# A change to a kernel

A Trainium2 kernel in raw Bass. Each change is traced through the code before it is run; then its result is given, and at the end why.

## The inputs

From the reference program:

~~~python
kernel_name = 'mk_flamingo_gated_d1_seqx_r8_a2ba96'
~~~

The reference program's inputs, by name, type and shape:

~~~text
x: float32 [4, 256, 256]
ctx_1024: float32 [4, 256, 128]
fside_BxSx2_0: float32 [4, 256, 2]
g_xattn: float32 [1]
g_ffn: float32 [1]
L0_xattn_Wq: float32 [256, 256]
L0_xattn_Wkv: float32 [128, 512]
L0_xattn_Wout: float32 [256, 256]
L0_xattn_bout: float32 [256]
L0_ffn_sw1: float32 [2, 256, 176]
L0_ffn_sb1: float32 [2, 176]
L0_ffn_sw2: float32 [2, 176, 256]
L0_ffn_sb2: float32 [2, 256]
L0_ffn_rw1: float32 [32, 256, 176]
L0_ffn_rb1: float32 [32, 176]
L0_ffn_rw2: float32 [32, 176, 256]
L0_ffn_rb2: float32 [32, 256]
L0_ffn_router_w: float32 [256, 32]
L0_ffn_router_b: float32 [32]
~~~

## The kernel

This version passes the check below. Parts that the changes do not touch are left out, as marked.

~~~python
from contextlib import ExitStack
import numpy as np
import concourse.bass as bass
from concourse import mybir
ALU = mybir.AluOpType
ACT = mybir.ActivationFunctionType
AX = mybir.AxisListType
F32 = mybir.dt.float32
F32R = mybir.dt.float32r
BF16 = mybir.dt.bfloat16
P = 128
WARM_UP, WARM_START = 7, 2
BANK = 512
def gated_cross_attention_moe(
    nc, x, ctx, pos, g_xattn, g_ffn, wq, wkv, wout, bout,
    sw1, sb1, sw2, sb2, rw1, rb1, rw2, rb2, router_w, router_b, out,
):
    B, N, D = x.shape
    C = ctx.shape[2]
    HD = 8
    H = D // HD
    NT = B * N // P
    TB = N // P
    KD = D // P
    GH = 4
    HR = P // GH
    NG = H // GH
    GROUPS = B * NG
    PAIRS = GROUPS // 2
    SLOT = HR // 2
    TOK = B * N
    HALF = TOK // 2
    SCALE = float(1.0 / np.sqrt(np.float32(HD)))
    EPS = 1e-5
    NS, _, HID = sw1.shape
    NE = rw1.shape[0]
    TOPK = 6
    UNUSED, TAKEN = float(np.float32(-3.0e38)), float(np.float32(3.0e38))
    RT = NE * HID // P
    assert RT * P == NE * HID and HALF == BANK and C == P
    SFULL, SREST = divmod(NS * HID, P)
    SHT = SFULL + 1
    TILES = SHT + RT
    RING, AHEAD = 4, 2
    SB_ROW = RT
    R_MAX = 3 * HD
    with ExitStack() as keep:
        def sb(name, shape, dt=F32, where=keep):
            return where.enter_context(nc.sbuf_tensor(name, shape, dt))
        def sem(name):
            return keep.enter_context(nc.semaphore(name))
# ... lines 52 to 54 left out
        ident = sb("ident", [P, P])
# ... lines 56 to 73 left out
        attn = sb("attn", [P, NT, D])
# ... lines 75 to 77 left out
        def sa(name, shape, dt=F32):
            return sb(name, shape, dt, early)
# ... lines 80 to 94 left out
        Vx = sa("Vx", [P, NT, H, HR])
        QK = [sa(f"QK{i}", [P, 2, N], F32R) for i in range(RING)]
        QT = [sa(f"QT{i}", [P, N], F32R) for i in range(2)]
        nmax = [sa(f"nmax{i}", [P, TB, GH]) for i in range(2)]
        probs = [sa(f"probs{i}", [P, TB, GH, N]) for i in range(2)]
        oT = [sa(f"oT{i}", [P, N]) for i in range(2)]
        rden = [sa(f"rden{i}", [P, TB, 2, GH]) for i in range(2)]
        Vpairs = Vx[:, :, :, :].rearrange("p n (m s h) r -> p n m s h r", s=2, h=GH)
        attnT = [Vx[:, n].rearrange("p h r -> p (h r)")[:, 0:TB * D].rearrange("p (t k q) -> p t k q", t=TB, k=KD)
                 for n in (0, 3)]
# ... lines 105 to 112 left out
        G = [sb(f"G{i}", [P, TOK]) for i in range(3)]
# ... lines 114 to 130 left out
        gd = nc.dram_tensor("gates_by_expert", [NE, TOK], F32, kind="Internal").ap()
        yT = xT32
        res = attn
        psum = keep.enter_context(nc.psum_tensor("psum", [P, 8, BANK], F32))
        banks = [psum[:, i, :] for i in range(8)]
# ... lines 136 to 152 left out
        t_mm, t_ok, s_mm, s_max, mhi_ok, m_ok, t2_mm, q2_ok, st_mm, exp_ok, pv_mm, o_ok, ot_mm, rd_ok, norm_ok = (
            sem(n) for n in ("t_mm", "t_ok", "s_mm", "s_max", "mhi_ok", "m_ok", "t2_mm", "q2_ok",
                             "st_mm", "exp_ok", "pv_mm", "o_ok", "ot_mm", "rd_ok", "norm_ok"))
        aT_mm, aT_ok, pj_mm, xn2_ok, x2T_mm, x2T_ok, rt_mm, lg_ok, pj_ok, xb_ok = (
            sem(n) for n in ("aT_mm", "aT_ok", "pj_mm", "xn2_ok", "x2T_mm", "x2T_ok", "rt_mm", "lg_ok", "pj_ok", "xb_ok"))
# ... lines 158 to 168 left out
        yT_ok = [sem(f"yT_ok{half}") for half in range(2)]
        A_CT, A_XT, A_Q, A_B1 = banks[0:2], banks[6:8], banks[0:2], banks[7]
        A_KV = [psum[:, 2:4, :], psum[:, 4:6, :]]
        S_BANK, ST_BANK, O_BANK, T_BANK, T2_BANK = banks[0:2], banks[2:5], banks[5], banks[6], banks[7]
        C_AT, C_PJ = T2_BANK, [[T2_BANK, T2_BANK] for b in range(B - 1)] + [[T2_BANK, T_BANK]]
        C_XT, C_RTT, C_RT = [banks[2], banks[3], banks[4], T_BANK], banks[1], banks[2]
        Y_BANK = banks[0:4]
        H_BANK, GT_BANK = banks[4:8], banks[6:8]
        E_BANK = banks[4:8]
        ATTN_STEPS = [NG * (b + 1) + 4 for b in range(B - 1)]
        PROJ_STEPS = {NG * (b + 1) + 6 + 2 * t: (b, t) for b in range(B - 1) for t in range(TB)}
        SCORE_HEADS = [(n + GH // 2) % GH for n in range(GH)]
        xf = x.rearrange("b (t p) d -> p (b t) d", p=P)
        of = out.rearrange("b (t p) d -> p (b t) d", p=P)
        def rows_to_partitions(v, n):
            return v.partition_broadcast(n)
        block = keep.enter_context(nc.Block())
        @block.sync
        def _(sp):
            cf = ctx.rearrange("b (t p) c -> p (b t) c", p=P)
            def load_rows(b):
                sp.dma_start(x_sb[:, TB * b:TB * b + TB, :], xf[:, TB * b:TB * b + TB, :]).then_inc(x_ld[b], 16)
            def load_context(b):
                sp.dma_start(ctx_sb[:, TB * b:TB * b + TB, :], cf[:, TB * b:TB * b + TB, :]).then_inc(ctx_ld[b], 16)
# ... lines 193 to 222 left out
            sp.dma_start(w2s[0:SREST, SFULL, :], sflat2[SFULL * P:NS * HID, :]).then_inc(ws_ld, 16)
            sp.wait_ge(norm_ok, PAIRS)
            w1v = rw1.rearrange("e (k p) h -> p k e h", p=P)
            w1d = w1[:, :, :].rearrange("p k (e h) -> p k e h", h=HID)
            w2v = rw2.rearrange("e h n -> (e h) n").rearrange("(t p) n -> p t n", p=P)
            def load_weights(c):
                e0, e1 = c * NE // 2, (c + 1) * NE // 2
                for k in range(KD):
                    sp.dma_start(w1d[:, k, e0:e1, :], w1v[:, k, e0:e1, :]).then_inc(w_ld[c], 16)
                t0, t1 = c * RT // 2, (c + 1) * RT // 2
                sp.dma_start(w2[:, t0:t1, :], w2v[:, t0:t1, :]).then_inc(w_ld[c], 16)
# ... lines 234 to 239 left out
            for r in range(RT):
                if r == len(G):
                    load_weights(1)
                if r >= len(G):
                    sp.wait_ge(hu_ok, 2 * (r - len(G)) + 2)
                first = r * P // HID
                cut = (first + 1) * HID - r * P
# ... lines 247 to 250 left out
                for a, z, e in parts:
                    sp.dma_start(G[r % len(G)][a:z, :],
                                 rows_to_partitions(gd[e, :], z - a)).then_inc(g_ld[r % len(G)], 16)
            for b in range(B):
                sp.wait_ge(res_ok, b + 1)
# ... lines 256 to 260 left out
            def then(ins):
                steps[0] += 1
                ins.then_inc(pool_step, 1)
                pool.wait_ge(pool_step, steps[0])
# ... lines 265 to 272 left out
            def inverse_root(n, tiles):
                pool.wait_ge(var_ok, n)
                pool.tensor_tensor(rough[:, tiles], veps[:, tiles], halves[:, tiles], ALU.pow).then_inc(root_ok, 1)
# ... lines 276 to 291 left out
            def residual_with_bias(n):
                if n == 0:
                    pool.wait_ge(act_step, 2)
                    pool.wait_ge(out_w_ld, 64)
                    then(pool.tensor_scalar(bout_sb[:, :], bout_sb[:, :], gx[:, 0:1], None, ALU.mult))
                    pool.wait_ge(xn_ok, NT)
                pool.tensor_tensor(x_sb[:, n, :], x_sb[:, n, :], bout_sb[:, :], ALU.add).then_inc(xb_ok, 1)
            def shared_weights(t):
                if t == 0:
                    pool.wait_ge(ws_ld, 16 * (KD + 2))
                rows = P if t < SFULL else SREST
                src1 = w1s[:, :, P * t:P * t + rows]
                src2 = w2s[0:rows, t, :]
                pool.tensor_copy(w1h[t][:, :, 0:rows], src1).then_inc(ws_hi, 1)
                pool.tensor_copy(w2h[t][0:rows, :], src2).then_inc(ws_hi, 1)
                pool.wait_ge(ws_hi, 2 * t + 2)
                pool.tensor_tensor(w1l[t][:, :, 0:rows], src1, w1h[t][:, :, 0:rows], ALU.subtract).then_inc(ws_ok, 1)
                pool.tensor_tensor(w2l[t][0:rows, :], src2, w2h[t][0:rows, :], ALU.subtract).then_inc(ws_ok, 1)
# ... lines 310 to 313 left out
            def shared_low_part(u):
                t, half = u // 2, u % 2
                rows = P if t < SFULL else SREST
                cols = slice(half * HALF, (half + 1) * HALF)
                pool.wait_ge(hh_ok, u + 1)
                pool.tensor_tensor(hl[t % 2][0:rows, cols], hr[half][0:rows, :], hh[t % 2][0:rows, cols],
                                   ALU.subtract).then_inc(hl_ok, 1)
# ... lines 321 to 353 left out
        def _(act):
            act.dma_start(pos_sb[:, :, :], pos.rearrange("b (t p) a -> p (b t) a", p=P)).then_inc(pos_ld, 16)
            def context(b):
                act.wait_ge(cT_mm, b + 1)
                act.activation(ctxT[:, TB * b:TB * b + TB, :],
                               A_CT[b % 2][:, (b // 2) * TB * P:(b // 2 + 1) * TB * P].rearrange("p (t q) -> p t q", q=P),
                               ACT.Copy).then_inc(cT_ok, 1)
            def normalise_rows(b, dst, done):
                for t in range(TB):
                    n = TB * b + t
                    act.activation(dst[:, t, :], x_sb[:, n, :], ACT.Identity, bias=shift[:, n:n + 1],
                                   scale=rstd[:, n:n + 1]).then_inc(done, 1)
            def evacuate(b):
                act.wait_ge(xT_mm, b + 1)
                act.activation(xnT[:, b], A_XT[b % 2].rearrange("p (t k q) -> p t k q", t=TB, k=KD), ACT.Copy).then_inc(xT_ok, 1)
            context(0)
            context(1)
            act.wait_ge(ang_ok, 1)
            act.activation(trig[:, :, :, :], ang[:, :, :].rearrange("p s (t f) -> p s t f", f=4), ACT.Sin).then_inc(trig_ok, 1)
            def read_values(b):
                act.wait_ge(kv_mm, TB * (b + 1))
                for second in range(2):
                    act.activation(Vpairs[:, TB * b:TB * b + TB, :, second, :, SLOT * second:SLOT * second + HD],
                                   A_KV[b % 2][:, :, D:2 * D].rearrange("p t (m s h d) -> p t m s h d", s=2, h=GH, d=HD)[:, :, :, second],
                                   ACT.Copy).then_inc(v_ok, 1)
            def evacuate_t(i):
                act.wait_ge(t_mm, i + 1)
                act.activation(QK[i % RING][:, :, :], T_BANK[:, :].rearrange("p (a n) -> p a n", a=2), ACT.Copy).then_inc(t_ok, 1)
            def high_parts(b):
                rows = slice(TB * b, TB * b + TB)
                q32, k32 = (qk32[b % 2][:, n].rearrange("p t (h d) -> p t h d", d=HD) for n in range(2))
                act.wait_ge(rot_ok, 2 * b + 1)
                act.activation(Kx[:, rows, :, 0:HD], k32, ACT.Copy).then_inc(hi_ok, 1)
                act.activation(Kx[:, rows, :, HD:2 * HD], k32, ACT.Copy)
                act.wait_ge(rot_ok, 2 * b + 2)
                act.activation(Qx[:, rows, :, 0:HD], q32, ACT.Copy).then_inc(hi_ok, 1)
                act.activation(Qx[:, rows, :, 2 * HD:3 * HD], q32, ACT.Copy).then_inc(qkv_read, 1)
            act.wait_ge(rstd_ok, 1)
            normalise_rows(0, xn[:, 0], xn_ok)
# ... lines 393 to 415 left out
            def exponentials(g, n):
                act.wait_ge(st_mm, 4 * g + n + 1)
                if n == 0 and g >= 2:
                    act.wait_ge(pv_mm, g - 1)
                act.activation(probs[g % 2][:, :, n, :],
                               ST_BANK[(4 * g + n) % 3][:, :].rearrange("p (t q) -> p t q", t=TB),
                               ACT.Exp, scale=SCALE).then_inc(exp_ok, 1)
            def queries_with_max(g):
                act.wait_ge(t2_mm, g + 1)
                act.activation(QT[g % 2][:, :], T2_BANK[:, 0:N], ACT.Copy).then_inc(q2_ok, 1)
            def step(i):
                g = i - 2
                if 0 <= g < GROUPS:
                    for n in range(3):
                        exponentials(g, n)
                if 0 <= i - 1 < GROUPS:
                    queries_with_max(i - 1)
                if 0 <= g < GROUPS:
                    exponentials(g, 3)
                if i + AHEAD < GROUPS:
                    evacuate_t(i + AHEAD)
                p = (i - 4) // 2
                if i % 2 == 0 and 0 <= p < PAIRS:
                    act.wait_ge(pv_mm, i - 2)
                    act.activation(oT[p % 2][:, :], O_BANK[:, 0:N], ACT.Copy).then_inc(o_ok, 1)
                if i in ATTN_STEPS:
                    transposed_attention(ATTN_STEPS.index(i))
            def transposed_attention(b):
                act.wait_ge(aT_mm, b + 1)
                if b >= 2:
                    act.wait_ge(pj_mm, TB * (b - 1))
                act.activation(attnT[b % 2], C_AT.rearrange("p (t k q) -> p t k q", t=TB, k=KD), ACT.Copy).then_inc(aT_ok, 1)
            for i in range(GROUPS + 3):
                step(i)
            act.wait_ge(norm_ok, PAIRS)
            transposed_attention(B - 1)
            act.wait_ge(b1_ok, 2)
            def shared_relu(u):
                t, half = u // 2, u % 2
                rows = P if t < SFULL else SREST
                act.wait_ge(h_mm, u + 1)
                if t == 1:
                    act.wait_ge(hl_ok, u - 1)
                if t == 2:
                    act.wait_ge(hl2_ok, u - 3)
                act.activation(hr[half][0:rows, :], H_BANK[half][0:rows, :], ACT.Relu,
                               bias=b1half[0:rows, t:t + 1], scale=1.0 / NS).then_inc(relu_ok, 1)
            def shared_high_part(u):
                t, half = u // 2, u % 2
                rows = P if t < SFULL else SREST
                if t >= 2:
                    act.wait_ge(y_mm, t - 1)
                act.wait_ge(relu_ok, u + 1)
                act.activation(hh[t % 2][0:rows, half * HALF:(half + 1) * HALF], hr[half][0:rows, :],
                               ACT.Copy).then_inc(hh_ok, 1)
            def second_rows(b):
                act.wait_ge(x2T_mm, b + 1)
                cols = slice(TB * b * P, TB * (b + 1) * P)
                act.activation(xT32[:, :, cols].rearrange("p k (t q) -> p k t q", t=TB),
                               C_XT[b].rearrange("p (t k q) -> p k t q", t=TB, k=KD), ACT.Copy).then_inc(x2T_ok, 1)
            def second_rows_high(b):
                cols = slice(TB * b * P, TB * (b + 1) * P)
                act.wait_ge(x2T_ok, b + 1)
                act.activation(xTh[:, :, cols], xT32[:, :, cols], ACT.Copy).then_inc(xh_ok[b // (B // 2)], 1)
            for b in range(B - 1):
                second_rows(b)
# ... lines 482 to 486 left out
            act.wait_ge(lgT_mm, B)
            act.activation(lgT[:, :], C_RTT[:, 0:N], ACT.Copy).then_inc(lgT_ok, 1)
            shared_relu(0)
            shared_high_part(0)
# ... lines 491 to 497 left out
            act.wait_ge(gT_mm, 1)
            act.activation(gTf[:, 0:HALF], GT_BANK[0][0:NE + NS, :], ACT.Copy).then_inc(gTf_ok[0], 1)
            for u in range(4, 6):
                shared_relu(u)
# ... lines 502 to 510 left out
            for half in range(2):
                act.wait_ge(y_done, half + 1)
                act.activation(yT[:, 0, half * HALF:(half + 1) * HALF], Y_BANK[half][:, :], ACT.Copy).then_inc(yT_ok[half], 1)
        @block.vector
        def _(dve):
            steps = [0]
            def then(ins):
                steps[0] += 1
                ins.then_inc(dve_step, 1)
                dve.wait_ge(dve_step, steps[0])
            TWO_PI = 2 * np.pi
            C1 = float(np.float32(6.28125))
            C2 = float(np.float32(TWO_PI - 6.28125))
            ROUND = float(1.5 * 2 ** 23)
            PI_BELOW = float(np.nextafter(np.float32(np.pi), np.float32(0)))
            FREQ1 = float(np.float32(10000.0) ** np.float32(-0.5))
            dve.memset(Kx[:, :, :, R_MAX:R_MAX + 2].bitcast(F32), 1.0)
            dve.memset(Kx[:, :, :, R_MAX + 2:HR].bitcast(F32), 0.0).then_inc(pads_ok, 1)
            dve.memset(consts[:, 0], 0.0).then_inc(consts_ok, 1)
            for n, value in enumerate((ROUND, -PI_BELOW)):
# ... lines 531 to 551 left out
            dve.scalar_tensor_tensor(out=ang[:, :, :], in0=ang[:, :, :], scalar=PI_BELOW, in1=both[2],
                                     op0=ALU.min, op1=ALU.max).then_inc(ang_ok, 1)
            def statistics(first, n):
                for t in range(first, first + n):
                    ins = dve.bn_stats(stats[:, t, :], x_sb[:, t, :])
                return ins
            roots = [0]
            def variances(first, n):
                rows = slice(first, first + n)
                for t in range(first, first + n):
                    ins = dve.bn_aggr(mv[:, t, :], stats[:, t, :])
                then(ins)
                dve.tensor_tensor(veps[:, rows], mv[:, rows, 1], consts[:, 3, NT:NT + n], ALU.add).then_inc(var_ok, 1)
            def inverse_deviations(first, n):
                rows = slice(first, first + n)
                roots[0] += 1
                dve.wait_ge(root_ok, roots[0])
                then(dve.tensor_tensor(newton[:, rows], rough[:, rows], rough[:, rows], ALU.mult))
                then(dve.tensor_tensor(newton[:, rows], newton[:, rows], veps[:, rows], ALU.mult))
                then(dve.scalar_tensor_tensor(out=newton[:, rows], in0=newton[:, rows], scalar=-0.5,
                                              in1=consts[:, 3, 0:n], op0=ALU.mult, op1=ALU.add))
                then(dve.tensor_tensor(rstd[:, rows], rough[:, rows], newton[:, rows], ALU.mult))
            def row_variances(first, n):
                for t in range(first, first + n, TB):
                    dve.wait_ge(x_ld[t // TB], 16)
                    ins = statistics(t, TB)
                then(ins)
                variances(first, n)
            def row_scales(first, n):
                rows = slice(first, first + n)
                inverse_deviations(first, n)
                dve.scalar_tensor_tensor(out=shift[:, rows], in0=mv[:, rows, 0], scalar=-1.0, in1=rstd[:, rows],
                                         op0=ALU.mult, op1=ALU.mult).then_inc(rstd_ok, 1)
            def normalise_rows(b, dst, done):
                for t in range(TB):
                    n = TB * b + t
                    dve.tensor_scalar(dst[:, t, :], x_sb[:, n, :], mv[:, n, 0:1], rstd[:, n:n + 1],
                                      ALU.subtract, ALU.mult).then_inc(done, 1)
            def multiply_turns(b, n, psum):
                rows = slice(TB * b, TB * b + TB)
                c8, s8 = (v[:, rows].rearrange("p t f c -> p t (f c)").unsqueeze(2).to_broadcast([P, TB, H, 8])
                          for v in (cos8, sin8))
                src = psum.rearrange("p t (h d) -> p t h d", d=HD)
                if b >= 2:
                    dve.wait_ge(rot_ok, 2 * (b - 1))
                for part, factor in enumerate((c8, s8)):
                    ins = dve.tensor_tensor(turned[b % 2][:, n, part].rearrange("p t (h d) -> p t h d", d=HD),
                                            src, factor, ALU.mult)
                ins.then_inc(turn_mul, 1)
            def add_turns(b, n):
                pairs = [v.rearrange("p t (m c) -> p (t m) c", c=2)
                         for v in (turned[b % 2][:, n, 0], turned[b % 2][:, n, 1], qk32[b % 2][:, n])]
                dve.wait_ge(turn_mul, 2 * b + 2 - n)
                if b >= 2:
                    dve.wait_ge(qkv_read, b - 1)
                    dve.wait_ge(lo_ok, 2 * (b - 1))
                dve.tensor_tensor(pairs[2][:, :, 0], pairs[0][:, :, 0], pairs[1][:, :, 1], ALU.add)
                dve.tensor_tensor(pairs[2][:, :, 1], pairs[0][:, :, 1], pairs[1][:, :, 0], ALU.add).then_inc(rot_ok, 1)
            row_variances(0, TB)
            row_variances(TB, TB)
# ... lines 612 to 636 left out
            def row_max(i, n):
                if n == 0 and i >= 2:
                    dve.wait_ge(m_ok, i - 1)
                dve.wait_ge(s_mm, 4 * i + n + 1)
                dve.tensor_reduce(nmax[i % 2][:, :, SCORE_HEADS[n]],
                                  S_BANK[n % 2][:, :].rearrange("p (t k) -> p t k", t=TB),
                                  AX.X, ALU.max, negate=True).then_inc(s_max, 1)
            def normalise(p):
                b, g = p // (NG // 2), p % (NG // 2)
                o = T2_BANK[:, 0:TB * P].rearrange("p (t h s c) -> p t s h c", t=TB, s=2, c=SLOT)
                if p >= 2:
                    dve.wait_ge(norm_ok, p - 1)
                dve.wait_ge(ot_mm, p + 1)
                dve.reciprocal(rden[p % 2][:, :, :, :], o[:, :, :, :, HD]).then_inc(rd_ok, 1)
                dve.wait_ge(rd_ok, p + 1)
                for second in range(2):
                    first = GH * HD * (2 * g + second)
                    dst = attn[:, TB * b:TB * b + TB, first:first + GH * HD].rearrange("p t (h d) -> p t h d", d=HD)
                    ins = dve.tensor_tensor(dst, o[:, :, second, :, 0:HD],
                                            rden[p % 2][:, :, second].unsqueeze(3).to_broadcast([P, TB, GH, HD]), ALU.mult)
                ins.then_inc(norm_ok, 1)
            def maxima(g):
                b, n = g // NG, g % NG
                dst = Qx[:, TB * b:TB * b + TB, GH * n:GH * n + GH, :]
                dve.wait_ge(s_max, 4 * g + 4)
                dve.tensor_tensor(dst[:, :, :, R_MAX], nmax[g % 2][:, :, :],
                                  consts[:, 0, 0:TB * GH].rearrange("p (t h) -> p t h", t=TB), ALU.add).then_inc(mhi_ok, 1)
                dve.wait_ge(mhi_ok, g + 1)
                dve.tensor_tensor(dst[:, :, :, R_MAX + 1], nmax[g % 2][:, :, :], dst[:, :, :, R_MAX],
                                  ALU.subtract).then_inc(m_ok, 1)
            def residual(b, t):
                n = TB * b + t
                if n == 0:
                    dve.wait_ge(act_step, 2)
                    dve.wait_ge(xb_ok, NT)
                dve.wait_ge(pj_mm, n + 1)
                dve.scalar_tensor_tensor(out=x_sb[:, n, :], in0=C_PJ[b][t][:, t * D:(t + 1) * D],
                                         scalar=gx[:, 0:1], in1=x_sb[:, n, :],
                                         op0=ALU.mult, op1=ALU.add).then_inc(pj_ok, 1)
            for i in range(GROUPS + 4):
                if i >= 6 and i % 2 == 0:
# ... lines 678 to 686 left out
                if i - 1 in PROJ_STEPS:
                    b, t = PROJ_STEPS[i - 1]
                    dve.wait_ge(pj_ok, TB * b + t + 1)
                    then(statistics(TB * b + t, 1))
                if i == GROUPS + 2:
                    variances(0, NT - TB)
                    inverse_deviations(0, NT - TB)
            for b in range(B - 1):
                normalise_rows(b, xn2[:, b], xn2_ok)
            normalise(PAIRS - 1)
            for t in range(TB):
                residual(B - 1, t)
            dve.wait_ge(pj_ok, NT)
            then(statistics(NT - TB, TB))
            variances(NT - TB, TB)
# ... lines 702 to 712 left out
            def per_expert(v):
                return v.unsqueeze(2).to_broadcast([P, NT, NE])
# ... lines 715 to 730 left out
            def shared_low_part(u):
                t, half = u // 2, u % 2
                rows = P if t < SFULL else SREST
                cols = slice(half * HALF, (half + 1) * HALF)
                dve.wait_ge(hh_ok, u + 1)
                dve.tensor_tensor(hl[t % 2][0:rows, cols], hr[half][0:rows, :], hh[t % 2][0:rows, cols],
                                  ALU.subtract).then_inc(hl2_ok, 1)
# ... lines 738 to 743 left out
            with dve.Fori(0, RT // len(G)) as it:
                for j in range(len(G)):
                    k = (SHT + j) % 2
                    for half in range(2):
                        cols = slice(half * HALF, (half + 1) * HALF)
                        if half == 0:
                            dve.wait_ge(g_ld[j], it * 32 + 32)
                        dve.wait_ge(h_mm, it * (2 * len(G)) + (2 * (SHT + j) + half + 1))
                        dve.scalar_tensor_tensor(out=hu[2 * (j % 2) + half][:, :], in0=H_BANK[2 * (j % 2) + half],
                                                 scalar=b1cols[:, bass.ds(it * len(G) + j, 1)], in1=G[j][:, cols],
                                                 op0=ALU.add, op1=ALU.mult).then_inc(hu_ok, 1)
                    for half in range(2):
                        cols = slice(half * HALF, (half + 1) * HALF)
                        dve.wait_ge(rhh_ok, it * (2 * len(G)) + (2 * j + half + 1))
                        dve.scalar_tensor_tensor(out=hl[k][:, cols], in0=hu[2 * (j % 2) + half][:, :], scalar=0.0, in1=hh[k][:, cols],
                                                 op0=ALU.max, op1=ALU.subtract).then_inc(rhl_ok, 1)
            def second_half_rows(half):
                dve.wait_ge(y_done, half + 1)
                dve.tensor_copy(yT[:, 1, half * HALF:(half + 1) * HALF], Y_BANK[2 + half][:, :]).then_inc(yT_ok[half], 1)
# ... lines 763 to 771 left out
        def _(pe):
            pe.wait_ge(ident_ok, 1)
            warmed = [0]
            def keep_warm(n, bank):
                for _ in range(n):
                    ins = pe.matmul(bank[:, 0:P], ident[:, :], ident[:, :], start=True, stop=True)
                ins.then_inc(warm, 1)
                warmed[0] += 1
                pe.wait_ge(warm, warmed[0])
            keep_warm(WARM_UP, A_B1)
            def context_transposed(b):
                pe.wait_ge(ctx_ld[b], 16)
                for t in range(TB):
                    n = ((b // 2) * TB + t) * P
                    ins = pe.transpose(A_CT[b % 2][:, n:n + P], ctx_sb[:, TB * b + t, :], ident[:, :])
                ins.then_inc(cT_mm, 1)
            def transposed_rows(b):
                pe.wait_ge(xn_ok, TB * (b + 1))
                if b >= 2:
                    pe.wait_ge(xT_ok, b - 1)
                for t in range(TB):
                    for k in range(KD):
                        n = (t * KD + k) * P
                        ins = pe.transpose(A_XT[b % 2][:, n:n + P], xn[:, b, t, k * P:(k + 1) * P], ident[:, :])
                ins.then_inc(xT_mm, 1)
            def keys_values(b):
                pe.wait_ge(wkv_ld, 16)
                pe.wait_ge(cT_ok, b + 1)
                if b >= 2:
                    pe.wait_ge(turn_mul, 2 * (b - 2) + 1)
                    pe.wait_ge(v_ok, TB * (b - 1))
                for t in range(TB):
                    pe.matmul(A_KV[b % 2][:, t, :], ctxT[:, TB * b + t, :], wkv_sb[:, :], start=True, stop=True).then_inc(kv_mm, 1)
            def queries(b):
                pe.wait_ge(xT_ok, b + 1)
                pe.wait_ge(cT_ok, B)
                pe.wait_ge(wq_ld, 16)
                if b >= 2:
                    pe.wait_ge(turn_mul, 2 * (b - 1))
                for t in range(TB):
                    for k in range(KD):
                        ins = pe.matmul(A_Q[b % 2][:, t * D:(t + 1) * D], xnT[:, b, t, k, :], wq_sb[:, k, :],
                                        start=(k == 0), stop=(k == KD - 1))
                ins.then_inc(q_mm, 1)
# ... lines 816 to 831 left out
            def transposes(i):
                b, g = i // NG, i % NG
                if i == 0:
                    pe.wait_ge(ident_ok, 2)
                if g == 0:
                    pe.wait_ge(qkv_read, b + 1)
                    pe.wait_ge(lo_ok, 2 * (b + 1))
                if i:
                    pe.wait_ge(t_ok, i)
                for a, src in enumerate((Qx, Kx)):
                    for t in range(TB):
                        n = (a * TB + t) * P
                        ins = pe.transpose(T_BANK[:, n:n + P].bitcast(F32R),
                                           src[:, TB * b + t, GH * g:GH * g + GH, :].rearrange("p h r -> p (h r)"),
                                           ident_r[:, :])
                ins.then_inc(t_mm, 1)
            def pairs(*calls):
                for half in range(TB):
                    for call in calls:
                        call(half)
            def score(i, n):
                h = slice(HR * SCORE_HEADS[n], HR * SCORE_HEADS[n] + HR)
                def call(qt):
                    if qt == 0 and n == 0:
                        pe.wait_ge(t_ok, i + 1)
                    if qt == 0 and 4 * i + n >= 2:
                        pe.wait_ge(s_max, 4 * i + n - 1)
                    ins = pe.matmul(S_BANK[n % 2][:, qt * N:(qt + 1) * N], QK[i % RING][h, 0, qt * P:(qt + 1) * P],
                                    QK[i % RING][h, 1, :], start=True, stop=True)
                    if qt == TB - 1:
                        ins.then_inc(s_mm, 1)
                return call
            def shifted_score(i, n):
                h = slice(HR * n, HR * n + HR)
                def call(kt):
                    if kt == 0 and n == 0:
                        pe.wait_ge(q2_ok, i + 1)
                    if kt == 0 and 4 * i + n >= 3:
                        pe.wait_ge(exp_ok, 4 * i + n - 2)
                    ins = pe.matmul(ST_BANK[(4 * i + n) % 3][:, kt * N:(kt + 1) * N],
                                    QK[i % RING][h, 1, kt * P:(kt + 1) * P], QT[i % 2][h, :], start=True, stop=True)
                    if kt == TB - 1:
                        ins.then_inc(st_mm, 1)
                return call
            def transposed_with_max(i):
                b, g = i // NG, i % NG
                pe.wait_ge(m_ok, i + 1)
                if i:
                    pe.wait_ge(q2_ok, i)
                if i >= 5 and i % 2:
                    pe.wait_ge(norm_ok, (i - 3) // 2)
                for b_done, step in enumerate(ATTN_STEPS):
                    if i == step:
                        pe.wait_ge(aT_ok, b_done + 1)
                if i in PROJ_STEPS:
                    b_done, t = PROJ_STEPS[i]
                    pe.wait_ge(pj_ok, TB * b_done + t + 1)
                for t in range(TB):
                    ins = pe.transpose(T2_BANK[:, t * P:(t + 1) * P].bitcast(F32R),
                                       Qx[:, TB * b + t, GH * g:GH * g + GH, :].rearrange("p h r -> p (h r)"),
                                       ident_r[:, :])
                ins.then_inc(t2_mm, 1)
            def values(i):
                b, g = i // NG, i % NG
                second = i % 2
                pe.wait_ge(exp_ok, 4 * i + 4)
                if i and not second:
                    pe.wait_ge(o_ok, i // 2)
                for kt in range(TB):
                    for h in range(GH):
                        ins = pe.matmul(O_BANK[HR * h:HR * h + HR, 0:N], Vx[:, TB * b + kt, GH * g + h, :], probs[i % 2][:, kt, h, :],
                                        start=(kt == 0 and not second), stop=(kt == TB - 1 and bool(second)),
                                        skip_group_check=True)
                ins.then_inc(pv_mm, 1)
            def outputs(p):
                pe.wait_ge(o_ok, p + 1)
                pe.wait_ge(q2_ok, min(2 * p + 5, GROUPS))
                if p:
                    pe.wait_ge(norm_ok, p)
                if 2 * p + 4 >= GROUPS:
                    pe.wait_ge(pj_ok, TB * (B - 1))
                for t in range(TB):
                    ins = pe.transpose(T2_BANK[:, t * P:(t + 1) * P], oT[p % 2][:, t * P:(t + 1) * P], ident[:, :])
                ins.then_inc(ot_mm, 1)
# ... lines 916 to 920 left out
            pe.wait_ge(xT_ok, 4)
            pe.transpose(A_B1[:, 0:TILES], b1rows[:, :], ident[0:TILES, 0:TILES]).then_inc(b1_mm, 1)
            transposes(1)
            pe.wait_ge(turn_mul, 2 * (B - 1))
# ... lines 925 to 930 left out
            def attention_transposed(b):
                pe.wait_ge(norm_ok, NG // 2 * (b + 1))
                if b < B - 1:
                    pe.wait_ge(q2_ok, ATTN_STEPS[b])
                if b:
                    pe.wait_ge(pj_ok, TB * b)
                for t in range(TB):
                    for k in range(KD):
                        n = (t * KD + k) * P
                        ins = pe.transpose(C_AT[:, n:n + P], attn[:, TB * b + t, k * P:(k + 1) * P], ident[:, :])
                ins.then_inc(aT_mm, 1)
            def output_projection(b, t):
                if t == 0:
                    pe.wait_ge(out_w_ld, 64)
                    pe.wait_ge(aT_ok, b + 1)
                if b < B - 1:
                    pe.wait_ge(q2_ok, min(NG * (b + 1) + 6 + 2 * t, GROUPS))
                for k in range(KD):
                    ins = pe.matmul(C_PJ[b][t][:, t * D:(t + 1) * D], attnT[b % 2][:, t, k, :], wout_sb[:, k, :],
                                    start=(k == 0), stop=(k == KD - 1))
                ins.then_inc(pj_mm, 1)
            for i in range(GROUPS + 3):
                new, shifted, weighted = i < GROUPS, 0 <= i - 2 < GROUPS, 0 <= i - 3 < GROUPS
                if new and shifted:
                    pairs(score(i, 0), shifted_score(i - 2, 0))
                    pairs(score(i, 1), shifted_score(i - 2, 1), shifted_score(i - 2, 2))
                elif new:
                    pairs(score(i, 0), score(i, 1))
                elif shifted:
                    pairs(shifted_score(i - 2, 0), shifted_score(i - 2, 1))
                    pairs(shifted_score(i - 2, 2))
                if 0 <= i - 1 < GROUPS:
                    transposed_with_max(i - 1)
                if i + AHEAD < GROUPS:
                    transposes(i + AHEAD)
                if new and shifted:
                    pairs(score(i, 2), shifted_score(i - 2, 3))
                    pairs(score(i, 3))
                elif new:
                    pairs(score(i, 2))
                    pairs(score(i, 3))
                elif shifted:
                    pairs(shifted_score(i - 2, 3))
                if weighted:
                    values(i - 3)
                if i >= 5 and i % 2:
                    outputs((i - 5) // 2)
                if i in ATTN_STEPS:
                    attention_transposed(ATTN_STEPS.index(i))
                if i in PROJ_STEPS:
                    output_projection(*PROJ_STEPS[i])
                if i > GROUPS:
                    keep_warm(3, S_BANK[0])
            outputs(PAIRS - 1)
            keep_warm(3, S_BANK[0])
            attention_transposed(B - 1)
            keep_warm(4, S_BANK[0])
            for t in range(TB):
                output_projection(B - 1, t)
            def second_rows_transposed(b):
                pe.wait_ge(xn2_ok, TB * (b + 1))
                for t in range(TB):
                    for k in range(KD):
                        n = (t * KD + k) * P
                        ins = pe.transpose(C_XT[b][:, n:n + P], xn2[:, b, t, k * P:(k + 1) * P], ident[:, :])
                ins.then_inc(x2T_mm, 1)
            def router_scores(b):
                pe.wait_ge(x2T_ok, b + 1)
                for k in range(KD):
                    ins = pe.matmul(C_RTT[NE * b:NE * b + NE, 0:N], rtw_sb[:, k, :],
                                    xT32[:, k, N * b:N * b + N], start=(k == 0), stop=(k == KD - 1))
                ins.then_inc(lgT_mm, 1)
            def hidden(t, k2, rows, halves=(0, 1), pair=0, r=None):
                for half in halves:
                    u = t * 2 + half
                    if r is None:
                        if t:
                            pe.wait_ge(relu_ok, u - 1)
                    elif isinstance(r, int) and r == 0:
                        pe.wait_ge(relu_ok, 2 * SHT - 1 + half)
                    elif isinstance(r, int) and r == 1:
                        pe.wait_ge(gTf_ok[half], 1)
                    else:
                        pe.wait_ge(hu_ok, r * 2 + half - 3)
                    pe.wait_ge(ws_ok, t * 2 + 1)
                    cols = slice(half * HALF, (half + 1) * HALF)
                    parts = [(w, v, k) for w, v in ((w1h, xTh), (w1l, xTh), (w1h, xTl)) for k in range(KD)]
                    for n, (w, v, k) in enumerate(parts):
                        if isinstance(t, int) and t == 0 and n in (0, 2 * KD):
                            pe.wait_ge((xl_ok if n else xh_ok)[half], B // 2)
                        ins = pe.matmul(H_BANK[2 * pair + half][0:rows, :], w[k2][:, k, 0:rows], v[:, k, cols],
                                        start=(n == 0), stop=(n == len(parts) - 1))
                    ins.then_inc(h_mm, 1)
# ... lines 1024 to 1040 left out
                second_rows_transposed(b)
            for b in range(B - 1):
                router_scores(b)
            keep_warm(5, O_BANK)
            second_rows_transposed(B - 1)
            hidden(0, 0, P, halves=(0,))
            router_scores(B - 1)
# ... lines 1048 to 1053 left out
            def gates_transposed(half):
                for c in range(NT // 2):
                    ins = pe.transpose(GT_BANK[half][0:NE + NS, c * P:(c + 1) * P], gates[:, half * (NT // 2) + c, :], ident[:, :])
                ins.then_inc(gT_mm, 1)
# ... lines 1058 to 1090 left out
_INS = ['x', 'ctx_1024', 'fside_BxSx2_0', 'g_xattn', 'g_ffn', 'L0_xattn_Wq', 'L0_xattn_Wkv', 'L0_xattn_Wout',
        'L0_xattn_bout', 'L0_ffn_sw1', 'L0_ffn_sb1', 'L0_ffn_sw2', 'L0_ffn_sb2', 'L0_ffn_rw1', 'L0_ffn_rb1',
        'L0_ffn_rw2', 'L0_ffn_rb2', 'L0_ffn_router_w', 'L0_ffn_router_b']
_OUTS = [((4, 256, 256), 'float32')]
def kernel(**inputs):
# ... lines 1096 to 1101 left out
    for name in _INS:
        a = _np.ascontiguousarray(inputs[name])
        arrays[f"in_{name}_dram"] = a
        args.append(nc.dram_tensor(f"in_{name}_dram", a.shape, _mybir.dt.from_np(a.dtype), kind="ExternalInput").ap())
    for i, (shape, dtype) in enumerate(_OUTS):
        dt = _mybir.dt.from_np(_np.dtype(dtype))
        args.append(nc.dram_tensor(f"out_{i}_dram", shape, dt, kind="ExternalOutput").ap())
# ... lines 1109 to 1113 left out
~~~

## The check

Each version is built for the chip and then run in the instruction-level simulator with its race detector on. The run must end, and the outputs must be finite and agree with the reference within bounds. A version can fail by a data race, a semaphore race, a deadlock, NaN or inf, wrong values, a read of memory that it has not written, or a refusal by the build. The simulator fills memory that was never written with NaN and refuses most reads of bytes that still belong to an earlier tile. The race detector takes semaphore waits and drains, with what follows from them, as order. Queue order serves between TensorE's matmuls and transposes, except in the row-tile case below; on another engine it does not order a compute instruction's write after an earlier compute instruction's read, whatever the distance. It also counts as data races, when nothing orders them, two engines on one PSUM bank and 32-partition quadrant, reads included; two matmuls from different row tiles of one tiling mode into one bank and quadrant; and two Pool instructions in which different Q7 cores both read or both write the same 16 partitions, the cores being counted from each operand's start partition. A wait on an engine's compute instruction covers its earlier compute instructions. Most reads of SBUF or PSUM bytes last written under another tensor's name are refused, padding included.

## Change 1, to the kernel above

~~~diff
--- before.py
+++ after.py
@@ -9,7 +9,7 @@
 F32R = mybir.dt.float32r
 BF16 = mybir.dt.bfloat16
 P = 128
-WARM_UP, WARM_START = 7, 2
+WARM_UP, WARM_START, WARM_FILL = 7, 8, 6
 BANK = 512
 def gated_cross_attention_moe(
     nc, x, ctx, pos, g_xattn, g_ffn, wq, wkv, wout, bout,
@@ -169,8 +169,10 @@
         yT_ok = [sem(f"yT_ok{half}") for half in range(2)]
         A_CT, A_XT, A_Q, A_B1 = banks[0:2], banks[6:8], banks[0:2], banks[7]
         A_KV = [psum[:, 2:4, :], psum[:, 4:6, :]]
-        S_BANK, ST_BANK, O_BANK, T_BANK, T2_BANK = banks[0:2], banks[2:5], banks[5], banks[6], banks[7]
-        C_AT, C_PJ = T2_BANK, [[T2_BANK, T2_BANK] for b in range(B - 1)] + [[T2_BANK, T_BANK]]
+        S_BANK, ST_BANK, T_BANK, T2_BANK = banks[0:3], banks[3:6], banks[6], banks[7]
+        O_BANK = T2_BANK[:, N:2 * N]
+        C_AT = [T_BANK] * (B - 1) + [T2_BANK]
+        C_PJ = [[T_BANK, T_BANK] for b in range(B - 1)] + [[T2_BANK, T_BANK]]
         C_XT, C_RTT, C_RT = [banks[2], banks[3], banks[4], T_BANK], banks[1], banks[2]
         Y_BANK = banks[0:4]
         H_BANK, GT_BANK = banks[4:8], banks[6:8]
@@ -178,6 +180,7 @@
         ATTN_STEPS = [NG * (b + 1) + 4 for b in range(B - 1)]
         PROJ_STEPS = {NG * (b + 1) + 6 + 2 * t: (b, t) for b in range(B - 1) for t in range(TB)}
         SCORE_HEADS = [(n + GH // 2) % GH for n in range(GH)]
+        SB = len(S_BANK)
         xf = x.rearrange("b (t p) d -> p (b t) d", p=P)
         of = out.rearrange("b (t p) d -> p (b t) d", p=P)
         def rows_to_partitions(v, n):
@@ -425,26 +428,31 @@
                 act.activation(QT[g % 2][:, :], T2_BANK[:, 0:N], ACT.Copy).then_inc(q2_ok, 1)
             def step(i):
                 g = i - 2
+                busy = i in ATTN_STEPS or i in PROJ_STEPS
+                if i - 1 in ATTN_STEPS:
+                    transposed_attention(ATTN_STEPS.index(i - 1))
                 if 0 <= g < GROUPS:
-                    for n in range(3):
-                        exponentials(g, n)
+                    exponentials(g, 0)
                 if 0 <= i - 1 < GROUPS:
                     queries_with_max(i - 1)
                 if 0 <= g < GROUPS:
+                    exponentials(g, 1)
+                if busy and i + AHEAD < GROUPS:
+                    evacuate_t(i + AHEAD)
+                if 0 <= g < GROUPS:
+                    exponentials(g, 2)
                     exponentials(g, 3)
-                if i + AHEAD < GROUPS:
+                if not busy and i + AHEAD < GROUPS:
                     evacuate_t(i + AHEAD)
                 p = (i - 4) // 2
                 if i % 2 == 0 and 0 <= p < PAIRS:
                     act.wait_ge(pv_mm, i - 2)
-                    act.activation(oT[p % 2][:, :], O_BANK[:, 0:N], ACT.Copy).then_inc(o_ok, 1)
-                if i in ATTN_STEPS:
-                    transposed_attention(ATTN_STEPS.index(i))
+                    act.activation(oT[p % 2][:, :], O_BANK, ACT.Copy).then_inc(o_ok, 1)
             def transposed_attention(b):
                 act.wait_ge(aT_mm, b + 1)
                 if b >= 2:
                     act.wait_ge(pj_mm, TB * (b - 1))
-                act.activation(attnT[b % 2], C_AT.rearrange("p (t k q) -> p t k q", t=TB, k=KD), ACT.Copy).then_inc(aT_ok, 1)
+                act.activation(attnT[b % 2], C_AT[b].rearrange("p (t k q) -> p t k q", t=TB, k=KD), ACT.Copy).then_inc(aT_ok, 1)
             for i in range(GROUPS + 3):
                 step(i)
             act.wait_ge(norm_ok, PAIRS)
@@ -639,7 +647,7 @@
                     dve.wait_ge(m_ok, i - 1)
                 dve.wait_ge(s_mm, 4 * i + n + 1)
                 dve.tensor_reduce(nmax[i % 2][:, :, SCORE_HEADS[n]],
-                                  S_BANK[n % 2][:, :].rearrange("p (t k) -> p t k", t=TB),
+                                  S_BANK[(4 * i + n) % SB][:, :].rearrange("p (t k) -> p t k", t=TB),
                                   AX.X, ALU.max, negate=True).then_inc(s_max, 1)
             def normalise(p):
                 b, g = p // (NG // 2), p % (NG // 2)
@@ -688,12 +696,12 @@
                     b, t = PROJ_STEPS[i - 1]
                     dve.wait_ge(pj_ok, TB * b + t + 1)
                     then(statistics(TB * b + t, 1))
-                if i == GROUPS + 2:
+                if i == GROUPS + 1:
                     variances(0, NT - TB)
-                    inverse_deviations(0, NT - TB)
+            normalise(PAIRS - 1)
+            inverse_deviations(0, NT - TB)
             for b in range(B - 1):
                 normalise_rows(b, xn2[:, b], xn2_ok)
-            normalise(PAIRS - 1)
             for t in range(TB):
                 residual(B - 1, t)
             dve.wait_ge(pj_ok, NT)
@@ -838,6 +846,11 @@
                     pe.wait_ge(lo_ok, 2 * (b + 1))
                 if i:
                     pe.wait_ge(t_ok, i)
+                if i - AHEAD - 1 in ATTN_STEPS:
+                    pe.wait_ge(aT_ok, ATTN_STEPS.index(i - AHEAD - 1) + 1)
+                if i - AHEAD - 1 in PROJ_STEPS:
+                    b_done, t_done = PROJ_STEPS[i - AHEAD - 1]
+                    pe.wait_ge(pj_ok, TB * b_done + t_done + 1)
                 for a, src in enumerate((Qx, Kx)):
                     for t in range(TB):
                         n = (a * TB + t) * P
@@ -854,9 +867,9 @@
                 def call(qt):
                     if qt == 0 and n == 0:
                         pe.wait_ge(t_ok, i + 1)
-                    if qt == 0 and 4 * i + n >= 2:
-                        pe.wait_ge(s_max, 4 * i + n - 1)
-                    ins = pe.matmul(S_BANK[n % 2][:, qt * N:(qt + 1) * N], QK[i % RING][h, 0, qt * P:(qt + 1) * P],
+                    if qt == 0 and 4 * i + n >= SB:
+                        pe.wait_ge(s_max, 4 * i + n - SB + 1)
+                    ins = pe.matmul(S_BANK[(4 * i + n) % SB][:, qt * N:(qt + 1) * N], QK[i % RING][h, 0, qt * P:(qt + 1) * P],
                                     QK[i % RING][h, 1, :], start=True, stop=True)
                     if qt == TB - 1:
                         ins.then_inc(s_mm, 1)
@@ -878,14 +891,10 @@
                 pe.wait_ge(m_ok, i + 1)
                 if i:
                     pe.wait_ge(q2_ok, i)
+                if i >= 4 and i % 2 == 0:
+                    pe.wait_ge(o_ok, (i - 2) // 2)
                 if i >= 5 and i % 2:
                     pe.wait_ge(norm_ok, (i - 3) // 2)
-                for b_done, step in enumerate(ATTN_STEPS):
-                    if i == step:
-                        pe.wait_ge(aT_ok, b_done + 1)
-                if i in PROJ_STEPS:
-                    b_done, t = PROJ_STEPS[i]
-                    pe.wait_ge(pj_ok, TB * b_done + t + 1)
                 for t in range(TB):
                     ins = pe.transpose(T2_BANK[:, t * P:(t + 1) * P].bitcast(F32R),
                                        Qx[:, TB * b + t, GH * g:GH * g + GH, :].rearrange("p h r -> p (h r)"),
@@ -895,11 +904,14 @@
                 b, g = i // NG, i % NG
                 second = i % 2
                 pe.wait_ge(exp_ok, 4 * i + 4)
+                pe.wait_ge(q2_ok, min(i + 3, GROUPS))
                 if i and not second:
                     pe.wait_ge(o_ok, i // 2)
+                if i >= 3 and second:
+                    pe.wait_ge(norm_ok, i // 2)
                 for kt in range(TB):
                     for h in range(GH):
-                        ins = pe.matmul(O_BANK[HR * h:HR * h + HR, 0:N], Vx[:, TB * b + kt, GH * g + h, :], probs[i % 2][:, kt, h, :],
+                        ins = pe.matmul(O_BANK[HR * h:HR * h + HR, :], Vx[:, TB * b + kt, GH * g + h, :], probs[i % 2][:, kt, h, :],
                                         start=(kt == 0 and not second), stop=(kt == TB - 1 and bool(second)),
                                         skip_group_check=True)
                 ins.then_inc(pv_mm, 1)
@@ -908,8 +920,6 @@
                 pe.wait_ge(q2_ok, min(2 * p + 5, GROUPS))
                 if p:
                     pe.wait_ge(norm_ok, p)
-                if 2 * p + 4 >= GROUPS:
-                    pe.wait_ge(pj_ok, TB * (B - 1))
                 for t in range(TB):
                     ins = pe.transpose(T2_BANK[:, t * P:(t + 1) * P], oT[p % 2][:, t * P:(t + 1) * P], ident[:, :])
                 ins.then_inc(ot_mm, 1)
@@ -931,20 +941,22 @@
             def attention_transposed(b):
                 pe.wait_ge(norm_ok, NG // 2 * (b + 1))
                 if b < B - 1:
-                    pe.wait_ge(q2_ok, ATTN_STEPS[b])
+                    pe.wait_ge(t_ok, min(ATTN_STEPS[b] + AHEAD + 1, GROUPS))
                 if b:
                     pe.wait_ge(pj_ok, TB * b)
                 for t in range(TB):
                     for k in range(KD):
                         n = (t * KD + k) * P
-                        ins = pe.transpose(C_AT[:, n:n + P], attn[:, TB * b + t, k * P:(k + 1) * P], ident[:, :])
+                        ins = pe.transpose(C_AT[b][:, n:n + P], attn[:, TB * b + t, k * P:(k + 1) * P], ident[:, :])
                 ins.then_inc(aT_mm, 1)
             def output_projection(b, t):
                 if t == 0:
                     pe.wait_ge(out_w_ld, 64)
                     pe.wait_ge(aT_ok, b + 1)
                 if b < B - 1:
-                    pe.wait_ge(q2_ok, min(NG * (b + 1) + 6 + 2 * t, GROUPS))
+                    pe.wait_ge(t_ok, min(NG * (b + 1) + 6 + 2 * t + AHEAD + 1, GROUPS))
+                    if t:
+                        pe.wait_ge(pj_ok, TB * b + t)
                 for k in range(KD):
                     ins = pe.matmul(C_PJ[b][t][:, t * D:(t + 1) * D], attnT[b % 2][:, t, k, :], wout_sb[:, k, :],
                                     start=(k == 0), stop=(k == KD - 1))
@@ -953,38 +965,36 @@
                 new, shifted, weighted = i < GROUPS, 0 <= i - 2 < GROUPS, 0 <= i - 3 < GROUPS
                 if new and shifted:
                     pairs(score(i, 0), shifted_score(i - 2, 0))
-                    pairs(score(i, 1), shifted_score(i - 2, 1), shifted_score(i - 2, 2))
+                    pairs(score(i, 1), shifted_score(i - 2, 1))
+                    pairs(score(i, 2), shifted_score(i - 2, 2))
                 elif new:
-                    pairs(score(i, 0), score(i, 1))
+                    pairs(score(i, 0), score(i, 1), score(i, 2))
                 elif shifted:
-                    pairs(shifted_score(i - 2, 0), shifted_score(i - 2, 1))
-                    pairs(shifted_score(i - 2, 2))
+                    pairs(shifted_score(i - 2, 0), shifted_score(i - 2, 1), shifted_score(i - 2, 2))
                 if 0 <= i - 1 < GROUPS:
                     transposed_with_max(i - 1)
                 if i + AHEAD < GROUPS:
                     transposes(i + AHEAD)
                 if new and shifted:
-                    pairs(score(i, 2), shifted_score(i - 2, 3))
-                    pairs(score(i, 3))
+                    pairs(score(i, 3), shifted_score(i - 2, 3))
                 elif new:
-                    pairs(score(i, 2))
                     pairs(score(i, 3))
                 elif shifted:
                     pairs(shifted_score(i - 2, 3))
                 if weighted:
                     values(i - 3)
+                else:
+                    keep_warm(WARM_FILL, ST_BANK[2])
                 if i >= 5 and i % 2:
                     outputs((i - 5) // 2)
                 if i in ATTN_STEPS:
                     attention_transposed(ATTN_STEPS.index(i))
                 if i in PROJ_STEPS:
                     output_projection(*PROJ_STEPS[i])
-                if i > GROUPS:
-                    keep_warm(3, S_BANK[0])
             outputs(PAIRS - 1)
             keep_warm(3, S_BANK[0])
             attention_transposed(B - 1)
-            keep_warm(4, S_BANK[0])
+            keep_warm(2, S_BANK[0])
             for t in range(TB):
                 output_projection(B - 1, t)
             def second_rows_transposed(b):
@@ -1041,7 +1051,7 @@
                 second_rows_transposed(b)
             for b in range(B - 1):
                 router_scores(b)
-            keep_warm(5, O_BANK)
+            keep_warm(5, banks[5])
             second_rows_transposed(B - 1)
             hidden(0, 0, P, halves=(0,))
             router_scores(B - 1)
~~~

### Trace

1. The diff, hunk by hunk.
 - Constants: `WARM_START` 2→8, new `WARM_FILL` = 6.
 - Banks: `S_BANK` 0-2, `ST_BANK` 3-5, T 6, T2 7. `O_BANK` is columns 256-511 of bank 7. `C_AT` and `C_PJ` for b<3 move to bank 6.
 - `SB` = 3.
 - ACT `step`: exponentials reordered, `evacuate_t` earlier on busy steps, `transposed_attention` one step later, `O_BANK` copy.
 - DVE: `row_max` bank index; `variances`, `inverse_deviations` and the last `normalise` moved.
 - PE `transposes`: waits on `aT_ok`/`pj_ok`. `score`: rotation over three banks.
 - PE `transposed_with_max`: `o_ok` wait added, `aT_ok`/`pj_ok` waits dropped.
 - PE `values`: `q2_ok` and `norm_ok` waits. `outputs`: `pj_ok` wait dropped.
 - PE `attention_transposed`, `output_projection`: `t_ok` waits, one `pj_ok`.
 - PE main loop: scores regrouped, `keep_warm(WARM_FILL, ST_BANK[2])` on unweighted steps, later fills altered.

2. Numbers. The output shape gives B=4, N=256, D=256. So TB=2, KD=2, H=32, NG=8, GROUPS=32, PAIRS=16. `ATTN_STEPS` = [12, 20, 28]; `PROJ_STEPS` keys are 14, 16, 22, 24, 30, 32.

3. Score rotation. Use u=4i+n writes bank u%3 after `s_max` ≥ u-2, which is the row maximum of use u-3, the previous user of that bank. `row_max` reads the same index. For u=3 (i=0, n=3) the wait is `s_max` ≥ 1, bank 0. Different row tiles never overlap in a bank, because the wait separates them. Consistent.

4. Can bank 7 collide now that O and T2 share it?
 - `values(j)` waits `q2_ok` ≥ min(j+3, 32), so T(j+2), issued in the same PE step, has been copied by ACT.
 - After odd `values(k-3)` ACT copies O. The next PE write is T(k), k even, with `pe.wait_ge(o_ok, (i - 2) // 2)`. At k=4 that is 1, the copy of pair 0.
 - `outputs(p)` at step 2p+5 is read by DVE. T(2p+5) waits `norm_ok` ≥ p+1, and `values(2p+3)` waits the same.
 - Tail: `outputs(14)` is at step 33; `values(31)` at step 34 waits `norm_ok` ≥ 15.
 ACT and DVE reads of bank 7 are also separated through these waits. No engine collision in the steady state.

5. Bank 6. At step 12 `attention_transposed(0)` waits `t_ok` ≥ 15. ACT step 12 is busy and evacuates T(14) within that step. `transposes(15)` at step 13 waits `aT_ok` ≥ 1, and ACT does that copy at the start of step 13. Projection (0,0) at step 14 waits `t_ok` ≥ 17; `transposes(17)` at step 15 waits `pj_ok` ≥ 1. At the end, projection (2,1) at step 32 is protected by `if b: pe.wait_ge(pj_ok, TB * b)`, 6 for b=3. The `pj_ok` wait in `transposes` sits just after the place of the dropped one, before score n=3. The DVE lines that call `residual` in the loop are left out, but nothing printed shows a cycle.

6. Does the accumulation in O survive sharing bank 7? `values` has `start=(kt == 0 and not second)`, so the odd group relies on set bits left by the even group. PE order: step 3 T(2), `values(0)`; step 4 T(3), `values(1)`. T(3) is four-quadrant `pe.transpose` into `T2_BANK`. The Trainium skill's PSUM page says that a first matmul clears written bits over the whole 2 KiB bank on the quadrants it writes, and describes packed transposes as carrying that flag. If this transpose carries it, `values(1)` overwrites what `values(0)` left. Rows of the first slot would take the second group's contribution, presumably zero padding, whose setup is not fully printed. `reciprocal` at `HD` would then see 0, give inf, and NaN follows. This is a strong value fault, first visible from `outputs(0)` at step 5 and `normalise(0)`.

7. The added fill: on which steps does it run, and who else uses bank 5? `weighted` is `0 <= i - 3 < GROUPS`, and the loop ends at i=34, so the else branch runs at i = 0, 1, 2. `ST_BANK[2]` is bank 5, columns 0-127, all partitions.
 At i=2 `shifted` is already true. `shifted_score(0, n)` writes `ST_BANK[(4 * i + n) % 3]`: n=0 bank 3, n=1 bank 4, n=2 bank 5, n=3 bank 3. All are issued before the fill.

8. Who reads bank 5 then? `exponentials(0, 2)` on ACT waits `st_mm` ≥ 3 and reads `ST_BANK[2]` in full, columns 0-511. The fill writes columns 0-127 of it after that matmul. Which PE wait orders the fill after this read?
 - `score(2, n)`: `t_ok` ≥ 3 and `s_max`; the first precedes ACT step 2, the second is DVE.
 - `shifted_score(0, 0)`: `q2_ok` ≥ 1. No `exp_ok` wait applies for n = 0, 1, 2, as 4i+n < 3.
 - `transposed_with_max(1)`: `m_ok` ≥ 2, `q2_ok` ≥ 1.
 - `transposes(4)`: `t_ok` ≥ 4, which is `evacuate_t(3)` in ACT step 1.
 - `shifted_score(0, 3)`: `exp_ok` ≥ 1, only `exponentials(0, 0)`.
 - `keep_warm` itself waits only on `warm`, after its matmuls.
 ACT step 2 runs exp 0, `queries_with_max(1)`, exp 1, then exp 2. None of the PE waits reaches exp 2, and no ACT wait before it refers to `warm`. The read and the fill are unordered: a TensorE write against a ScalarE read, same bytes, same bank, every quadrant.

9. Is a later wait able to save it? `values(0)` waits `exp_ok` ≥ 4, but at step 3, after the fill. It does not help.

10. Remaining places. At steps 0 and 1 bank 5 was `A_KV[1]`; `turn_mul` ≥ 6 is printed, and the rest of the waits are in left-out lines, so that early use stays undecided. `keep_warm(5, banks[5])` keeps its bank number. `variances(0, 6)` at i=33 follows the statistics of row 5 in the same iteration. `inverse_deviations` after `normalise(15)` only delays work. No deadlock appears.

11. Weighing. The fill at step 2 races with `exponentials(0, 2)` on every schedule, since no semaphore chain joins them. The written-bit loss of step 6 comes later, at step 4 and after, and would show as inf or NaN. The race is met first, so the forecast is a data race on bank 5.

Verdict before the run: it fails with a data race (chance of passing: 3 in 100).

### Result

The version failed with a data race.

~~~text
PsumBankConflict: PSUM bank conflict (core 0): PE WRITE(psum) and the earlier Activation READ(psum) both use PSUM bank 5, partitions 0-31, and nothing orders them: the earlier instruction is Activation instruction #53 and engine PE is only synchronized with Activation instructions through #50.
Prior Instruction I-566 : ACT Activation wait:S[st_mm]>=3 out=[dt.float32@probs0_set+512:[[2048, 128], [1024, 2], [1, 256]]] in=[dt.float32@psum_set+2560:[[4096, 128], [1, 512]], 0, 0.3535533845424652, 0] func=ActivationFunctionType.Exp  update:S[exp_ok]++1
Current Instruction I-2211 :  PE Matmult out=[dt.float32@psum_set+2560:[[4096, 128], [1, 128]]] in=[dt.float32@ident_set:[[128, 128], [1, 128]], dt.float32@ident_set:[[128, 128], [1, 128]]] start_tensor_calc=True stop_tensor_calc=True tile_size=(128, 128) tile_position=(0, 0) 
~~~

## Trying a fix

Step 8 found it: #53, waiting `st_mm` >= 3, is `exponentials(0, 2)`; the PE matmul is the step-2 fill, synchronized only through #50. The fill needs `exp_ok` >= 3. Step 6's written-bit loss also needs mending: every odd group must reseed O through PE.

~~~diff
--- before.py
+++ after.py
@@ -168,4 +168,5 @@
         xl_ok = [sem(f"xl_ok{half}") for half in range(2)]
         yT_ok = [sem(f"yT_ok{half}") for half in range(2)]
+        seed_ok = sem("seed_ok")
         A_CT, A_XT, A_Q, A_B1 = banks[0:2], banks[6:8], banks[0:2], banks[7]
         A_KV = [psum[:, 2:4, :], psum[:, 4:6, :]]
@@ -449,4 +450,7 @@
                     act.wait_ge(pv_mm, i - 2)
                     act.activation(oT[p % 2][:, :], O_BANK, ACT.Copy).then_inc(o_ok, 1)
+                if i % 2 and 0 <= i - 3 < GROUPS:
+                    act.wait_ge(pv_mm, i - 2)
+                    act.activation(oT[(i - 3) // 2 % 2][:, :], O_BANK, ACT.Copy).then_inc(seed_ok, 1)
             def transposed_attention(b):
                 act.wait_ge(aT_mm, b + 1)
@@ -894,4 +898,6 @@
                 if i >= 4 and i % 2 == 0:
                     pe.wait_ge(o_ok, (i - 2) // 2)
+                if i >= 3 and i % 2:
+                    pe.wait_ge(seed_ok, (i - 1) // 2)
                 if i >= 5 and i % 2:
                     pe.wait_ge(norm_ok, (i - 3) // 2)
@@ -910,8 +916,12 @@
                 if i >= 3 and second:
                     pe.wait_ge(norm_ok, i // 2)
+                if second:
+                    pe.wait_ge(seed_ok, i // 2 + 1)
+                    pe.matmul(O_BANK, ident[:, :], oT[i // 2 % 2][:, :], start=True, stop=False,
+                              skip_group_check=True)
                 for kt in range(TB):
                     for h in range(GH):
                         ins = pe.matmul(O_BANK[HR * h:HR * h + HR, :], Vx[:, TB * b + kt, GH * g + h, :], probs[i % 2][:, kt, h, :],
-                                        start=(kt == 0 and not second), stop=(kt == TB - 1 and bool(second)),
+                                        start=(kt == 0 and not second), stop=(kt == TB - 1),
                                         skip_group_check=True)
                 ins.then_inc(pv_mm, 1)
@@ -919,4 +929,5 @@
                 pe.wait_ge(o_ok, p + 1)
                 pe.wait_ge(q2_ok, min(2 * p + 5, GROUPS))
+                pe.wait_ge(seed_ok, min(p + 2, PAIRS))
                 if p:
                     pe.wait_ge(norm_ok, p)
@@ -985,4 +996,6 @@
                     values(i - 3)
                 else:
+                    if shifted:
+                        pe.wait_ge(exp_ok, 4 * (i - 2) + 3)
                     keep_warm(WARM_FILL, ST_BANK[2])
                 if i >= 5 and i % 2:
~~~

`exp_ok` >= 3 orders the step-2 fill after `exponentials(0, 2)`, whose inputs PE has already issued. ACT saves each even group in the pair's `oT`; the identity matmul restores it before the odd group, whatever the transposes cleared. The new `seed_ok` waits keep that copy apart from PE and DVE in bank 7. Risks are a waiting cycle through left-out DVE lines, or another fault hidden behind the race; the printed order shows no cycle. Chance of passing: 77 in 100.

The patched version failed with a data race.

~~~text
RaceCondition: Single-core race (core 0)
READ(QK2) without proper synchronization with prior op WRITE(QK2) which is Activation instruction #122, but this READ is only synchronized with Activation instructions through #119.
Prior Instruction I-713 : ACT Activation wait:S[t_mm]>=15 out=[dt.float32r@QK2_set:[[512, 128], [1, 512]]] in=[dt.float32@psum_set+3072:[[4096, 128], [1, 512]], 0, 1, 0] func=ActivationFunctionType.Copy  update:S[t_ok]++1
Current Instruction I-2741 :  PE Matmult wait:S[exp_ok]>=41 out=[dt.float32@psum_set+2048:[[4096, 128], [1, 256]]] in=[dt.float32r@QT0_set+24576:[[256, 32], [1, 256]], dt.float32r@QK2_set+49408:[[512, 32], [1, 128]]] start_tensor_calc=True stop_tensor_calc=True tile_size=(32, 128) tile_position=(96, 0) 
~~~

### A second try, on top of the first

The run shows the bank 5 race gone, and another fault it hid now shows. ACT #122 waits `t_mm` >= 15: it is `evacuate_t(14)`, writing QK2, as 14 % 4 is 2. The PE matmul waits `exp_ok` >= 41, 4*10+3-2: `shifted_score(10, 3)`, still reading QK2. Step 12 is busy, so the change puts that copy before `exponentials(10, 2)` and `exponentials(10, 3)`; the latter's `st_mm` >= 44 covered all four reads before. PE issues `transposes(14)` ahead of that matmul, so `t_mm` does not cover it. The same happens at each busy step with i + AHEAD < GROUPS. The transposes there must follow the last shifted score; moving them, rather than the copy, keeps the early evacuation.

~~~diff
--- before.py
+++ after.py
@@ -985,5 +985,6 @@
                 if 0 <= i - 1 < GROUPS:
                     transposed_with_max(i - 1)
-                if i + AHEAD < GROUPS:
+                busy = i in ATTN_STEPS or i in PROJ_STEPS
+                if not busy and i + AHEAD < GROUPS:
                     transposes(i + AHEAD)
                 if new and shifted:
@@ -993,4 +994,6 @@
                 elif shifted:
                     pairs(shifted_score(i - 2, 3))
+                if busy and i + AHEAD < GROUPS:
+                    transposes(i + AHEAD)
                 if weighted:
                     values(i - 3)
~~~

On busy steps `t_mm` now counts transposes issued after every shifted score of group i - 2, so the early copy cannot overwrite a live ring slot. The delayed transposes wait on nothing from ACT later than `exponentials(g, 0)` of their own step, while `score(i, 3)` needs only `row_max(i, 0)`, so no cycle shows. Left-out DVE and Pool lines, or another hidden fault in the later phases or in the seeded accumulation, remain the risk. Chance of passing: 80 in 100.

The patched version passed the check.

The run confirms both waits: the fill and the early `QK2` copy no longer race. The patch cures both faults and keeps O in bank 7 and the early evacuation; transposes on busy steps come later, and O costs an extra copy and a seed matmul per pair.

The first try's "must reseed" is too strong: no run tested the written-bit loss, or the seed alone. The patched version was not run on a chip.

## Why change 1 failed

The stated check decides the first fault: two engines on one bank and quadrant need semaphore order. Before the change no fill ran at i = 2, and the next writer of an `ST_BANK` bank in the loop waited on `exp_ok` for the exponential that had read it.

The second fault is an unordered overwrite in SBUF. A ring slot may be overwritten only after its last reader on another engine, and the writer's waits have to reach that reader, by counting it or something ordered after it. `evacuate_t(i + 2)` refills the slot of group i - 2, as `RING` is 4. Before the change it stood after `exponentials(i - 2, 3)`, whose `st_mm` wait came after all four shifted scores. Before the early call the `st_mm` waits reach only `shifted_score(i - 2, 1)`, and `t_mm` counted transposes issued after `shifted_score(i - 2, 2)` but before `shifted_score(i - 2, 3)`, so that last read was left uncovered. Moving the busy-step transposes behind those scores makes `t_mm` cover them, since a wait on an engine's compute instruction covers its earlier compute instructions.

A chip could be harmed by the fill too. By the PSUM page of the Trainium skill, an overlapping TensorE write and ScalarE read raise `PSUM_COLLISION` and return wrong data; an early fill would replace the scores. Not run there.

The trace in hindsight. Steps 7 and 8 decided it and hold: the fill runs at i = 0, 1, 2, and every PE wait before the third fill stops short of `exponentials(0, 2)`.

Step 5 followed bank 6 through busy step 12 and noted that ACT evacuates T(14) there, but did not ask which `QK` slot that copy fills. The ring was not recounted, so step 10 passed on without the second race, which the first try uncovered.

Step 6, loss of the first group's sum through cleared written bits, is conditional on the transpose's flag and on zero padding whose setup is left out. Neither failing run could decide it: the first stopped earlier, and the second already had the seed. The patched version reseeds O with `start=True`, so it does not rest on the bits that the even group left.

Step 10 left the early use of bank 5 open. The fills at i = 0 and 1 are unchanged in the patched version and passed the check, although the lines that order them are left out.

To carry over. When filler matmuls are added into a PSUM bank, list every earlier read or write of that bank, in the quadrants written, by another engine for each loop trip on which the filler runs. Check that the PE waits reach that access, by counting it or something ordered after it, and do not stop at an earlier count of the same semaphore. Check also that the other engine's next access waits for the filler. When a copy into a ring buffer is moved earlier, do the same for the slot it overwrites: the waits it used to stand behind may have been its only protection.
